# A change to a kernel

A Trainium2 kernel in raw Bass. Each change is traced through the code before it is run; then its result is given, and at the end why.

## The inputs

The reference program's inputs, by name, type and shape:

~~~text
x: float32 [12500, 128]
src: int32 [212500]
dst: int32 [212500]
edge_attr_128: float32 [212500, 128]
edge_weight: float32 [212500]
L0_gnn_W: float32 [128, 128]
L0_gnn_b: float32 [128]
L1_gnn_W1: float32 [128, 512]
L1_gnn_b1: float32 [512]
L1_gnn_W2: float32 [512, 128]
L1_gnn_b2: float32 [128]
L1_gnn_gamma: float32 [128]
L1_gnn_beta: float32 [128]
~~~

## The kernel

This version passes the check below. Parts that the changes do not touch are left out, as marked.

~~~python
import concourse.bass as bass
from concourse import mybir
from contextlib import ExitStack
F32 = mybir.dt.float32
I32 = mybir.dt.int32
ALU = mybir.AluOpType
ACT = mybir.ActivationFunctionType
AX = mybir.AxisListType
P = 128
COLS = 8
GROUP = COLS * P
HALF = 4
WIN = 128
# ... lines 14 to 19 stand in the diff
        self.edges = edge_attr.shape[0]
        self.hidden = w1.shape[1]
        assert self.feat == P and self.hidden % P == 0
        self.groups = 2 * -(-self.edges // (2 * GROUP))
        self.cols = self.groups * COLS
        self.pads = self.groups * GROUP - self.edges
        self.tail = self.edges - (self.groups - 1) * GROUP
        assert 0 < self.tail < GROUP
        self.rows = P * (-(-self.nodes // P) + 1)
        self.zero_repeats = next(n for n in range(10, 0, -1) if self.nodes % n == 0)
        self.spare_len = self.rows - self.nodes
        assert self.spare_len <= self.nodes // self.zero_repeats
        self.chunk = HALF * P
        self.chunks = -(-self.nodes // self.chunk)
        self.lag = self.groups // 2 - HALF * (self.chunks - 1)
        assert self.lag > 0
        assert self.chunks % DEPTH == 1
def allocator(nc, ctx, whole):
    sb = lambda name, shape, dt=F32: ctx.enter_context(nc.sbuf_tensor(name, shape, dt))
    ps = lambda name, shape: ctx.enter_context(nc.psum_tensor(name, shape, F32))
    sem = lambda name: whole.enter_context(nc.semaphore(name))
    return sb, ps, sem
class Kept:
    def __init__(self, nc, ctx, s):
        sb, _, self_sem = allocator(nc, ctx, ctx)
# ... lines 45 to 54 left out
        self.base = sb("base", [1, s.groups], I32)
# ... lines 56 to 63 left out
        self.beta = sb("beta_sb", [1, P])
        self.b_all = sb("b_all", [P, P])
        self.gamma_all = sb("gamma_all", [P, P])
        self.beta_all = sb("beta_all", [P, P])
        self.eps = sb("eps_sb", [P, 1])
        self.src_over = sb("src_over", [P, s.cols])
# ... lines 70 to 76 stand in the diff
    return table[s.nodes:s.rows, :].rearrange("r f -> (r f)").rearrange("(p c) -> p c", p=P)
def prepare(nc, s, kept, src, dst, weight, w, b, w1, b1, w2, b2, gamma, beta, x1_rows, tables):
    with ExitStack() as ctx:
        sb, ps, sem = allocator(nc, ctx, kept.whole)
        src_i = sb("src_i", [P, s.cols], I32)
        dst_i = sb("dst_i", [P, s.cols], I32)
        base_f = sb("base_f", [1, s.groups])
# ... lines 84 to 104 left out
        least = sb("least", [1, s.groups])
        early = sb("early", [1, s.groups])
# ... lines 107 to 117 left out
            sp.dma_start(kept.w2[:], w2.rearrange("(j p) f -> p j f", p=P)).then_inc(weights_loaded, 16)
            sp.dma_start(kept.b1[:], b1).then_inc(weights_loaded, 16)
            for row, vector in ((kept.b, b), (kept.b2, b2), (kept.gamma, gamma), (kept.beta, beta)):
                sp.dma_start(row[:], vector).then_inc(weights_loaded, 16)
            sp.wait_ge(weights_loaded, 16 * 9)
        @block.scalar
# ... lines 124 to 133 stand in the diff
            pool.memset(kept.ident[:], 0.0).then_inc(consts_set, 1)
            pool.memset(kept.ones[:], 1.0).then_inc(consts_set, 1)
            pool.memset(kept.eps[:], EPS).then_inc(consts_set, 1)
            pool.wait_ge(consts_set, 3)
            pool.affine_select(out=kept.ident[:], in_=kept.ident[:], compare_op=ALU.not_equal, fill=1.0,
                               base=0, pattern=[[-1, P]], channel_multiplier=1).then_inc(masks_ready, 1)
# ... lines 140 to 143 left out
            pool.iota(least[:].rearrange("p (j u) -> p j u", u=2), pattern=[[P, s.groups // 2], [0, 2]],
# ... lines 145 to 149 left out
        def _(dve):
# ... lines 151 to 162 left out
            dve.tensor_tensor(kept.rel[:, 0:s.cols].rearrange("p (g k) -> p g k", k=COLS),
                              kept.dst_f[:].rearrange("p (g k) -> p g k", k=COLS),
                              ps_base[:, 0:s.groups].unsqueeze(2).to_broadcast([P, s.groups, COLS]),
# ... lines 166 to 170 left out
            dve.tensor_tensor(under[:], under[:], over[:], ALU.add).then_inc(marks_joined, 1)
# ... lines 172 to 179 left out
            dve.scalar_tensor_tensor(out=kept.outside[:], in0=ps_count[0:1, 0:1], scalar=float(-s.pads),
                                     in1=early_count[:], op0=ALU.add, op1=ALU.add).then_inc(finished, 1)
# ... lines 182 to 184 left out
            dve.tensor_copy(kept.b_all[:], ps_gamma[:, 2 * P:3 * P]).then_inc(finished, 1)
# ... lines 186 to 189 left out
        def _(pe):
            pe.wait_ge(consts_set, 3)
            pe.wait_ge(base_ready, 1)
            pe.matmul(ps_base[:, 0:s.groups], kept.ones[0:1, :], base_f[:], start=True, stop=True).then_inc(base_spread, 1)
# ... lines 194 to 199 left out
def load_edge_group(sp, s, edge_attr, out, g, loaded, lots_loaded):
    if not isinstance(g, int) or g < s.groups - 1:
        rows = edge_attr[bass.ds(g * GROUP, GROUP), :].rearrange("(p k) f -> p (k f)", p=P)
        sp.dma_start(out, rows).then_inc(loaded, 16)
        return
    whole, part = divmod(s.tail, COLS)
    used = part * s.feat
# ... lines 207 to 209 left out
    if part:
        lots += [(out[whole:whole + 1, 0:used], last[whole * COLS:s.tail, :].rearrange("(p k) f -> p (k f)", k=part)),
                 (out[whole:whole + 1, used:], other[whole:whole + 1, used:])]
    filled = whole + (part > 0)
    lots += [(out[filled:P, :], other[filled:P, :])]
    for to, rows in lots:
        sp.dma_start(to, rows).then_inc(lots_loaded, 16)
    sp.wait_ge(lots_loaded, 16 * len(lots))
    sp.sem_inc(loaded, 16)
def general_edges(nc, s, kept, name, rows_from, gather_at, limit, scatter_at, edge_attr, table):
    with ExitStack() as ctx:
        sb, ps, sem = allocator(nc, ctx, kept.whole)
        index = sb(f"{name}_index", [P, 1], I32)
        rows = sb(f"{name}_rows", [P, P])
# ... lines 224 to 229 left out
        step = sb(f"{name}_step", [P, 1])
        target = sb(f"{name}_target", [P, 1], I32)
# ... lines 232 to 244 left out
        target_ready = sem(f"{name}_target_ready")
# ... lines 246 to 251 left out
        def _(sp):
            if edge_attr is not None:
                with sp.Fori(0, s.groups - 1) as g:
                    load_edge_group(sp, s, edge_attr, attr[:], g, attr_loaded, lots_loaded)
                    sp.wait_ge(value_ready, g * COLS + COLS)
                    passed(sp, kept)
                load_edge_group(sp, s, edge_attr, attr[:], s.groups - 1, attr_loaded, lots_loaded)
        @block.gpsimd
        def _(pool):
            with pool.Fori(0, s.groups) as g:
                for k in range(COLS):
                    n = g * COLS + (k + 1)
                    pool.wait_ge(index_ready, n)
                    passed(pool, kept)
                    pool.indirect_dma_start(rows[:], None, rows_from, bass.IndirectOffsetOnAxis(index[:, 0:1], 0)).then_inc(rows_gathered, 16)
                    pool.wait_ge(target_ready, n)
                    passed(pool, kept)
                    pool.wait_ge(summed_ready, n)
                    passed(pool, kept)
                    pool.indirect_dma_start(table, bass.IndirectOffsetOnAxis(target[:, 0:1], 0), summed[:], None,
                                            compute_op=ALU.add).then_inc(rows_added, 16)
                    pool.wait_ge(rows_added, n * 16)
                    passed(pool, kept)
        @block.vector
        def _(dve):
            with dve.Fori(0, s.groups) as g:
                if edge_attr is not None:
                    dve.wait_ge(attr_loaded, g * 16 + 16)
                    passed(dve, kept)
                for k in range(COLS):
                    n = g * COLS + (k + 1)
                    col = bass.ds(g * COLS + k, 1)
# ... lines 284 to 292 left out
                    dve.scalar_tensor_tensor(out=step[:], in0=kept.spare[:], scalar=to[:], in1=repeats[:],
                                             op0=ALU.subtract, op1=ALU.mult).then_inc(step_ready, 1)
                    dve.wait_ge(step_ready, n)
                    dve.tensor_tensor(target[:], step[:], to[:], ALU.add).then_inc(target_ready, 1)
                    dve.wait_ge(rows_gathered, n * 16)
                    if edge_attr is None:
                        dve.tensor_scalar(value[:], rows[:], kept.weight[:, col], None, ALU.mult).then_inc(value_ready, 1)
                    else:
                        dve.tensor_tensor(value[:], rows[:], attr[:, k * P:(k + 1) * P], ALU.add).then_inc(value_ready, 1)
                    dve.wait_ge(rows_added, n * 16)
                    passed(dve, kept)
        @block.tensor
        def _(pe):
            with pe.Fori(0, s.groups) as g:
                for k in range(COLS):
                    n = g * COLS + (k + 1)
                    pe.wait_ge(to_ready, n)
                    pe.matmul(ps_at[:, 0:P], to[:].to_broadcast([P, P]), kept.ident[:], start=True, stop=True).then_inc(at_spread, 1)
# ... lines 311 to 313 left out
        def _(act):
            with act.Fori(0, s.groups) as g:
# ... lines 316 to 319 left out
def scatter_edges(nc, s, kept, x, tables):
    halves = 2 * s.groups
    with ExitStack() as ctx:
        sb, ps, sem = allocator(nc, ctx, kept.whole)
# ... lines 324 to 330 left out
        target = sb("s_target", [P, 4, HALF], I32)
        mixed = sb("s_mixed", [P, 2, HALF, P])
        rows = sb("s_rows", [P, 4, HALF, P])
# ... lines 334 to 345 left out
        target_ready = sem("s_target_ready")
# ... lines 347 to 349 left out
        rows_ready = sem("s_rows_ready")
        turns = sem("s_turns")
        added = [sem(f"s_added{t}") for t in range(TABLES)]
        block = ctx.enter_context(nc.Block())
        def steps(engine, one):
            with engine.Fori(0, s.groups // 2) as j:
                for u in range(2):
                    for h in range(2):
                        one(j, u, h, j * 4 + (2 * u + h))
        @block.sync
        def _(sp):
            with sp.Fori(0, s.groups // 2) as j:
                for u in range(2):
                    sp.wait_ge(rows_summed, j * 4 + (2 * u + 2))
                    passed(sp, kept)
                    first = sp.value_load(kept.base[0:1, bass.ds(j * 2 + u, 1)], min_val=0, max_val=s.nodes - WIN)
                    sp.dma_start(window[:, u, :], x[bass.ds(first, WIN), :]).then_inc(window_loaded[u], 16)
        @block.tensor
        def _(pe):
            pe.sem_inc(mix_summed, 2)
            pe.sem_inc(rows_summed, 4)
            pe.sem_inc(at_spread, 1)
            def spread(n, i):
                pe.wait_ge(at_ready, n + 1)
                for t in range(HALF):
                    done = pe.matmul(ps_at[i][:, t * P:(t + 1) * P], at[:, i, t:t + 1].to_broadcast([P, P]),
                                     kept.ident[:], start=True, stop=True)
                done.then_inc(at_spread, 1)
            def one(j, u, h, n):
                pe.wait_ge(hot_ready, n * HALF + HALF)
                pe.wait_ge(same_ready, n + 2)
                for t in range(HALF):
                    done = pe.matmul(ps_mix[h][:, t * P:(t + 1) * P], hot[:, h, t, :], same[:, h, t, :],
                                     start=True, stop=True)
                done.then_inc(mix_summed, 1)
                spread(n + 1, 1 - h)
                if h == 0:
                    pe.wait_ge(window_loaded[u], j * 16 + 16)
                pe.wait_ge(rows_ready, n + 1)
                pe.wait_ge(mixed_ready, n + 1)
                for t in range(HALF):
                    done = pe.matmul(ps_rows[h][:, t * P:(t + 1) * P], mixed[:, h, t, :], window[:, u, :],
                                     start=True, stop=True)
                done.then_inc(rows_summed, 1)
            spread(0, 0)
            steps(pe, one)
        @block.vector
        def _(dve):
            dve.sem_inc(same_ready, 1)
            dve.tensor_copy(iota[:], kept.iota[:]).then_inc(iota_ready, 1)
            dve.wait_ge(iota_ready, 1)
            def one(j, u, h, n):
                q = 2 * u + h
                cols = bass.ds(n * HALF, HALF)
                dve.wait_ge(mix_summed, n + 1)
                for t in range(HALF):
                    col = bass.ds(n * HALF + t, 1)
                    dve.tensor_scalar(hot[:, h, t, :], iota[:], kept.rel[:, col], kept.weight[:, col],
                                      ALU.is_equal, ALU.mult).then_inc(hot_ready, 1)
                dve.wait_ge(at_spread, n + 2)
                for t in range(HALF):
                    dve.scalar_tensor_tensor(out=repeat[:, t, :], in0=ps_at[h][:, t * P:(t + 1) * P],
                                             scalar=kept.src_f[:, bass.ds(n * HALF + t, 1)], in1=kept.earlier[:],
                                             op0=ALU.is_equal, op1=ALU.mult, accum_out=repeats[:, t:t + 1]).then_inc(repeats_ready, 1)
                dve.tensor_tensor(same[:, h], ps_at[h][:].rearrange("p (t e) -> p t e", e=P),
                                  kept.src_f[:, cols].unsqueeze(2).to_broadcast([P, HALF, P]), ALU.is_equal).then_inc(same_ready, 1)
                dve.wait_ge(repeats_ready, n * HALF + HALF)
                dve.scalar_tensor_tensor(out=back[:], in0=repeats[:], scalar=1.0, in1=kept.src_over[:, cols],
                                         op0=ALU.min, op1=ALU.mult).then_inc(back_ready, 1)
                dve.wait_ge(turns, n * HALF + HALF)
                dve.wait_ge(back_ready, n + 1)
                dve.tensor_tensor(target[:, q], kept.src_f[:, cols], back[:], ALU.subtract).then_inc(target_ready, 1)
            steps(dve, one)
        @block.scalar
        def _(act):
            act.sem_inc(rows_ready, 2)
            def take(n, i):
                act.activation(at[:, i, :], kept.src_f[:, bass.ds(n * HALF, HALF)], ACT.Copy).then_inc(at_ready, 1)
            take(0, 0)
            def one(j, u, h, n):
                act.wait_ge(at_spread, n + 1)
                passed(act, kept)
                take(n + 1, 1 - h)
                act.wait_ge(rows_summed, n + 3)
                act.wait_ge(mix_summed, n + 3)
                act.activation(mixed[:, h], ps_mix[h][:].rearrange("p (t e) -> p t e", e=P), ACT.Copy).then_inc(mixed_ready, 1)
                act.wait_ge(rows_summed, n + 5)
                act.wait_ge(turns, n * HALF + HALF)
                act.activation(rows[:, 2 * u + h], ps_rows[h][:].rearrange("p (t f) -> p t f", f=P), ACT.Copy).then_inc(rows_ready, 1)
            steps(act, one)
        @block.gpsimd
        def _(pool):
# ... lines 442 to 462 stand in the diff
        sb, ps, sem = allocator(nc, ctx, kept.whole)
        index = sb("r_index", [P, 4, HALF], I32)
        rows = sb("r_rows", [P, 4, HALF, P])
        attr = sb("r_attr", [P, 2, COLS * P])
        hot = sb("r_hot", [P, 4, HALF, WIN])
        ps_sum = [ps(f"r_ps_sum{i}", [P, HALF * P]) for i in range(2)]
# ... lines 469 to 487 left out
        ps_out = ps("r_ps_out", [P, 4 * P])
# ... lines 489 to 502 left out
        def steps(engine, one, beside):
            def pair(j, block):
                for q in range(4):
                    one(j, q // 2, q % 2, j * 4 + q, (lambda: beside(q, *block)) if block else lambda: None)
            with engine.Fori(0, s.lag) as j:
                pair(j, None)
            with engine.Fori(s.lag, s.groups // 2) as j:
                i = j - s.lag
                pair(j, (i, i * P, i))
            left = -(-(s.nodes - (s.chunks - 1) * s.chunk) // P)
            for k in range(left):
                for q in range(4):
                    beside(q, s.groups // 2 - s.lag + k, s.nodes - (left - k) * P, s.chunks * HALF - left + k)
        @block.sync
        def _(sp):
            def load(g, u):
                sp.wait_ge(used, g * 2 + 2)
                passed(sp, kept)
                load_edge_group(sp, s, edge_attr, attr[:, u], g, attr_loaded[u], lots_loaded)
            with sp.Fori(0, s.groups // 2 - 1) as j:
                for u in range(2):
                    load(j * 2 + u, u)
            for u in range(2):
                load(s.groups - 2 + u, u)
        @block.gpsimd
        def _(pool):
            with pool.Fori(0, s.groups // 2) as j:
                for q in range(4):
                    n = j * 4 + q
                    pool.wait_ge(index_ready, n + 1)
                    passed(pool, kept)
                    pool.wait_ge(used, n + 1)
                    passed(pool, kept)
                    for t in range(HALF):
                        pool.indirect_dma_start(rows[:, q, t, :], None, x1_rows,
                                                bass.IndirectOffsetOnAxis(index[:, q, t:t + 1], 0)).then_inc(rows_gathered[q], 16)
        @block.tensor
        def _(pe):
            pe.sem_inc(used, 4)
            def one(j, u, h, n, beside):
                if h == 0:
                    pe.wait_ge(attr_loaded[u], j * 16 + 16)
                    pe.wait_ge(sums_added, j * 2 + (u + 1))
                pe.wait_ge(hot_ready, n * HALF + HALF)
                for t in range(HALF):
                    k = h * HALF + t
                    pe.matmul(ps_sum[u][:, 0:WIN], attr[:, u, k * P:(k + 1) * P], hot[:, 2 * u + h, t, :], start=k == 0, stop=False)
                pe.wait_ge(rows_gathered[2 * u + h], j * (16 * HALF) + 16 * HALF)
                for t in range(HALF):
                    done = pe.matmul(ps_sum[u][:, 0:WIN], rows[:, 2 * u + h, t, :], hot[:, 2 * u + h, t, :],
                                     start=False, stop=h == 1 and t == HALF - 1)
                done.then_inc(used, 1)
                beside()
            def beside(q, i, first, slot):
                if q == 0:
                    pe.wait_ge(sums_added, 2 * s.lag + 2 + i * 2 if not isinstance(i, int) else s.groups + 2)
                    for j in range(J):
                        done = pe.matmul(ps_hid[:, j * P:(j + 1) * P], kept.w1[:, j * P:(j + 1) * P], ut[:, bass.ds(first, P)],
                                         start=True, stop=True)
                    done.then_inc(hid_ready, 1)
                if q == 1:
                    pe.wait_ge(relu_ready, i * J + J)
                    for j in range(J):
                        pe.matmul(ps_out[:, 0:P], hid[:, j, :], kept.w2[:, j, :], start=j == 0, stop=False)
                    pe.matmul(ps_out[:, 0:P], kept.ones[0:1, :], kept.b2[:], start=False, stop=True).then_inc(mlp_ready, 1)
            steps(pe, one, beside)
        @block.scalar
        def _(act):
            def indices(n, q):
                act.activation(index[:, q, :], kept.src_f[:, bass.ds(n * HALF, HALF)], ACT.Copy).then_inc(index_ready, 1)
            def one(j, u, h, n, beside):
                act.wait_ge(used, n + 4)
                passed(act, kept)
                indices(n + 3, (2 * u + h + 3) % 4)
                beside()
            def beside(q, i, first, slot):
# ... lines 579 to 586 left out
                if q == 3:
                    act.wait_ge(y_ready, i + 1)
                    passed(act, kept)
                    if isinstance(i, int):
                        act.wait_ge(y_stored, 16 * i + 16)
                    act.dma_start(out[bass.ds(first, P), :], y[:]).then_inc(y_stored, 16)
            act.sem_inc(y_stored, 16)
            for n in range(3):
                indices(n, n)
            steps(act, one, beside)
            blocks = s.groups // 2 - s.lag + -(-(s.nodes - (s.chunks - 1) * s.chunk) // P)
            act.wait_ge(y_stored, 16 * blocks + 16)
        @block.vector
        def _(dve):
            dve.sem_inc(sums_added, 2)
            dve.memset(ut[:], 0.0).then_inc(sums_cleared, 1)
            def heat(n, q):
                for t in range(HALF):
                    col = bass.ds(n * HALF + t, 1)
                    dve.tensor_scalar(hot[:, q, t, :], iota, kept.rel[:, col], None, ALU.is_equal).then_inc(hot_ready, 1)
            def one(j, u, h, n, beside):
                dve.wait_ge(used, n + 3)
                heat(n + 2, (2 * u + h + 2) % 4)
                beside()
                if h == 1:
                    first = dve.value_load(kept.base[0:1, bass.ds(j * 2 + u, 1)], min_val=0, max_val=s.nodes - WIN)
                    into = ut[:, bass.ds(first, WIN)]
                    dve.wait_ge(sums_added, j * 2 + (u + 2))
                    passed(dve, kept)
                    dve.wait_ge(used, n + 5)
                    passed(dve, kept)
                    dve.tensor_tensor(into, into, ps_sum[u][:, 0:WIN], ALU.add).then_inc(sums_added, 1)
            def moments(k, i):
# ... lines 620 to 622 left out
                passed(dve, kept)
# ... lines 624 to 630 left out
            def beside(q, i, first, slot):
                own = x1_sb[:, bass.ds(slot, 1), :].rearrange("p t f -> p (t f)")
                if q == 2:
                    dve.wait_ge(mlp_ready, i + 1)
                    dve.tensor_tensor(val[:, 0, :], ps_out[:, 0:P], own, ALU.add).then_inc(val_ready[0], 1)
                    moments(0, i)
                if q == 3:
# ... lines 638 to 641 left out
                    dve.tensor_tensor(unit, unit, kept.beta_all[:], ALU.add).then_inc(shifted, 1)
                    dve.wait_ge(shifted, i + 1)
                    dve.tensor_tensor(val[:, 1, :], unit, own, ALU.add).then_inc(val_ready[1], 1)
                    moments(1, i)
                    dve.wait_ge(y_stored, i * 16 + 16)
                    passed(dve, kept)
# ... lines 648 to 650 left out
            heat(0, 0)
            heat(1, 1)
            dve.wait_ge(sums_cleared, 1)
            steps(dve, one, beside)
def first_norm(nc, s, kept, x, x1_sb, tables, x1_rows):
    T = len(tables)
# ... lines 657 to 663 stand in the diff
        both = sb("both1", [P, 2, HALF, 2])
        sd = sb("sd1", [P, 2, HALF])
        rsd = sb("rsd1", [P, 2, HALF])
# ... lines 667 to 673 stand in the diff
        biased = sem("biased")
        h_ready = sem("h_ready")
        stats_ready = sem("stats_ready1")
        both_ready = sem("both_ready1")
        sd_ready = sem("sd_ready1")
        rsd_ready = sem("rsd_ready1")
        x1_ready = sem("x1_ready")
        x1_stored = sem("x1_stored")
        block = ctx.enter_context(nc.Block())
        last = s.nodes - s.chunk
        def start(c):
            return last if isinstance(c, int) and c == s.chunks - 1 else c * s.chunk
        def rows(table, c):
            return table[bass.ds(start(c), s.chunk), :].rearrange("(t p) f -> p t f", p=P)
        def each(engine, ahead, one):
            ahead(0, 0)
            with engine.Fori(0, s.chunks // DEPTH) as j:
                for q in range(DEPTH):
                    ahead(j * DEPTH + (q + 1), (q + 1) % DEPTH)
                    one(j * DEPTH + q, q)
# ... lines 694 to 723 stand in the diff
            def summed(c, q):
                u = q % 2
                pe.wait_ge(part_loaded[q], (c - q) * (16 * T // DEPTH) + 16 * T)
                for t in range(HALF):
                    for k in range(T):
                        done = pe.matmul(ps_axt[u][:, t * P:(t + 1) * P], part[:, q, k, t, :], kept.ident[:],
                                         start=k == 0, stop=k == T - 1)
                done.then_inc(axt_summed, 1)
            def product(c, q):
                u = q % 2
                pe.wait_ge(axt_ready, c + 1)
                for t in range(HALF):
                    done = pe.matmul(ps_out[u][:, t * P:(t + 1) * P], axt[:, u, t * P:(t + 1) * P], kept.w[:], start=True, stop=True)
                done.then_inc(out_ready, 1)
            each(pe, summed, product)
        @block.scalar
        def _(act):
            def copied(c, q):
                u = q % 2
                act.wait_ge(out_ready, c + 1)
                act.wait_ge(axt_summed, c + 1)
# ... lines 745 to 747 left out
                act.wait_ge(both_ready, c * HALF + HALF)
                act.activation(sd[:, u, :], both[:, u, :, 1], ACT.Sqrt, bias=kept.eps[:]).then_inc(sd_ready, 1)
            each(act, copied, rooted)
        @block.vector
        def _(dve):
# ... lines 753 to 760 stand in the diff
                    dve.bn_stats(stats[:, u, t, :], h[:, u, t, :]).then_inc(stats_ready, 1)
                dve.wait_ge(stats_ready, c * HALF + HALF)
                passed(dve, kept)
                for t in range(HALF):
                    dve.bn_aggr(both[:, u, t, :], stats[:, u, t, :]).then_inc(both_ready, 1)
            def normed(c, q):
                u = q % 2
                dve.wait_ge(sd_ready, c + 1)
                dve.reciprocal(rsd[:, u, :], sd[:, u, :]).then_inc(rsd_ready, 1)
                dve.wait_ge(rsd_ready, c + 1)
                passed(dve, kept)
                for t in range(HALF):
# ... lines 773 to 795 stand in the diff
        sb, ps, sem = allocator(nc, ctx, kept.whole)
        hid = sb("hid", [P, J, s.chunk])
        h = sb("h2", [P, HALF, P])
        g = sb("g2", [P, HALF, P])
        y = sb("y2", [P, 2, HALF, P])
        stats = sb("stats2", [P, 2, HALF, 6])
# ... lines 802 to 805 left out
        ps_out = [ps(f"ps_mlp{i}", [P, s.chunk]) for i in range(2)]
# ... lines 807 to 809 left out
        h_ready = sem("h2_ready")
# ... lines 811 to 821 left out
        def start(c):
            return s.nodes - s.chunk if isinstance(c, int) and c == s.chunks - 1 else c * s.chunk
        def each(engine, one):
            with engine.Fori(0, s.chunks // 2) as j:
                one(j * 2, 0)
                one(j * 2 + 1, 1)
            one(s.chunks - 1, 0)
        @block.tensor
        def _(pe):
            def one(c, u):
                for j in range(J):
                    done = pe.matmul(ps_hid[j][:], kept.w1[:, j * P:(j + 1) * P], ut[:, bass.ds(start(c), s.chunk)],
                                     start=True, stop=True)
                    done.then_inc(hid_ready, 1)
                pe.wait_ge(relu_ready, c * J + J)
                for t in range(HALF):
                    for j in range(J):
                        pe.matmul(ps_out[u][:, t * P:(t + 1) * P], hid[:, j, t * P:(t + 1) * P], kept.w2[:, j, :],
                                  start=j == 0, stop=False)
                    done = pe.matmul(ps_out[u][:, t * P:(t + 1) * P], kept.ones[0:1, :], kept.b2[:], start=False, stop=True)
                done.then_inc(mlp_ready, 1)
            each(pe, one)
        @block.scalar
        def _(act):
            act.sem_inc(mlp_ready, 1)
            def one(c, u):
                act.wait_ge(mlp_ready, c + 1)
                for j in range(J):
                    act.wait_ge(hid_ready, c * J + (j + 1))
                    act.activation(hid[:, j, :], ps_hid[j][:], ACT.Relu, bias=kept.b1[:, j:j + 1]).then_inc(relu_ready, 1)
                for i in range(2):
                    act.wait_ge(both_ready[i], c * HALF + HALF)
                    act.activation(sd[:, i, :], both[:, i, :, 1], ACT.Sqrt, bias=kept.eps[:]).then_inc(sd_ready[i], 1)
            each(act, one)
        @block.vector
        def _(dve):
            def norm(i, c, u, value, out, done):
# ... lines 859 to 861 left out
                passed(dve, kept)
# ... lines 863 to 867 left out
                passed(dve, kept)
# ... lines 869 to 871 left out
            def one(c, u):
                own = x1_sb[:, bass.ds(c * HALF, HALF), :]
                dve.wait_ge(mlp_ready, c + 2)
                dve.tensor_tensor(h[:], ps_out[u][:].rearrange("p (t f) -> p t f", f=P), own, ALU.add).then_inc(h_ready, 1)
                dve.wait_ge(h_ready, c + 1)
                passed(dve, kept)
                norm(0, c, u, h, g, normed)
                dve.wait_ge(normed, c * HALF + HALF)
                dve.tensor_tensor(g[:], g[:], kept.gamma_all[:].unsqueeze(1).to_broadcast([P, HALF, P]), ALU.mult).then_inc(scaled, 1)
                dve.wait_ge(scaled, c + 1)
                dve.tensor_tensor(g[:], g[:], kept.beta_all[:].unsqueeze(1).to_broadcast([P, HALF, P]), ALU.add).then_inc(shifted, 1)
                dve.wait_ge(shifted, c + 1)
                dve.tensor_tensor(h[:], g[:], own, ALU.add).then_inc(joined, 1)
                dve.wait_ge(joined, c + 1)
                passed(dve, kept)
                dve.wait_ge(y_stored[u], (c - u) * 8 + 16)
                passed(dve, kept)
                norm(1, c, u, h, y[:, u], y_ready)
                dve.wait_ge(y_ready, c * HALF + HALF)
                passed(dve, kept)
            each(dve, one)
        @block.sync
        def _(sp):
            sp.sem_inc(y_stored[0], 16)
            sp.sem_inc(y_stored[1], 16)
            def one(c, u):
                sp.wait_ge(y_ready, c * HALF + HALF)
                passed(sp, kept)
                if isinstance(c, int):
                    sp.wait_ge(y_stored[1], 16 + 16 * (s.chunks // 2))
                sp.dma_start(out[bass.ds(start(c), s.chunk), :].rearrange("(t p) f -> p t f", p=P), y[:, u])\
                    .then_inc(y_stored[u], 16)
            each(sp, one)
            sp.wait_ge(y_stored[0], 16 + 16 * (s.chunks // 2 + 1))
            sp.wait_ge(y_stored[1], 16 + 16 * (s.chunks // 2))
def transposed_sums(nc, s, kept, u_table, ut):
    with ExitStack() as ctx:
        sb, ps, sem = allocator(nc, ctx, kept.whole)
        rows = sb("u_rows", [P, HALF, P])
# ... lines 911 to 915 left out
        def start(c):
            return s.nodes - s.chunk if isinstance(c, int) else c * s.chunk
        def each(engine, one):
            with engine.Fori(0, s.chunks - 1) as c:
                one(c)
            one(s.chunks - 1)
        @block.sync
        def _(sp):
            def one(c):
                sp.dma_start(rows[:], u_table[bass.ds(start(c), s.chunk), :].rearrange("(t p) f -> p t f", p=P)).then_inc(rows_loaded, 16)
                sp.wait_ge(copied, c + 1)
                passed(sp, kept)
            each(sp, one)
        @block.tensor
        def _(pe):
            def one(c):
                pe.wait_ge(rows_loaded, c * 16 + 16)
                for t in range(HALF):
                    done = pe.matmul(ps_t[:, t * P:(t + 1) * P], rows[:, t, :], kept.ident[:], start=True, stop=True)
                done.then_inc(turned, 1)
            each(pe, one)
        @block.vector
        def _(dve):
            def one(c):
                dve.wait_ge(turned, c + 1)
                passed(dve, kept)
                dve.tensor_copy(ut[:, bass.ds(start(c), s.chunk)], ps_t[:]).then_inc(copied, 1)
            each(dve, one)
            dve.wait_ge(copied, s.chunks)
def zero_spare_rows(nc, s, kept, tables):
    with ExitStack() as ctx:
        sb, ps, sem = allocator(nc, ctx, kept.whole)
        spare_zeroed = sem("spare_zeroed")
        block = ctx.enter_context(nc.Block())
        @block.sync
        def _(sp):
# ... lines 952 to 958 stand in the diff
        zeros = sb(f"{name}_zeros", [P, s.rows])
        zeros_set = sem(f"{name}_zeros_set")
        zeroed = sem(f"{name}_zeroed")
        block = ctx.enter_context(nc.Block())
        @block.vector
# ... lines 964 to 966 left out
        def _(sp):
            sp.wait_ge(zeros_set, 1)
            for table in tables:
                sp.dma_start(table.rearrange("(p c) f -> p (c f)", p=P), zeros[:]).then_inc(zeroed, 16)
            sp.wait_ge(zeroed, 16 * len(tables))
def gnn(nc, x, src, dst, edge_attr, weight, w, b, w1, b1, w2, b2, gamma, beta, out):
    s = Shapes(x, edge_attr, w1)
    scratch = lambda name: nc.dram_tensor(name, (s.rows, s.feat), F32, kind="Internal").ap()
    tables = [scratch(f"ax_part{t}") for t in range(TABLES)]
    x1_rows, u_table = scratch("x1_rows"), scratch("u_table")
    with ExitStack() as ctx:
        kept = Kept(nc, ctx, s)
        prepare(nc, s, kept, src, dst, weight, w, b, w1, b1, w2, b2, gamma, beta, x1_rows, tables)
        outside = lambda: nc.values_load(kept.outside[0:1, 0:1], min_val=0, max_val=s.edges)
        with nc.If(outside() > 0):
            zero_spare_rows(nc, s, kept, tables)
            general_edges(nc, s, kept, "g0", x, kept.dst_f, s.nodes - 1, kept.src_f, None, tables[0])
        with nc.Else():
            scatter_edges(nc, s, kept, x, tables)
        x1_sb = ctx.enter_context(nc.sbuf_tensor("x1_sb", [P, s.chunks * HALF, P], F32))
        first_norm(nc, s, kept, x, x1_sb, tables, x1_rows)
        ut = ctx.enter_context(nc.sbuf_tensor("ut", [P, s.nodes], F32))
        with nc.If(outside() > 0):
            zero_tables(nc, s, kept, "z1", [u_table])
            general_edges(nc, s, kept, "g1", x1_rows, kept.src_f, s.nodes, kept.dst_f, edge_attr, u_table)
            transposed_sums(nc, s, kept, u_table, ut)
            perceptron(nc, s, kept, ut, x1_sb, out)
        with nc.Else():
            gather_edges(nc, s, kept, x1_rows, edge_attr, ut, x1_sb, out)
def kernel(**inputs):
# ... lines 997 to 1000 left out
    groups = 2 * -(-e // (2 * GROUP))
    def columns(a, pad):
        full = np.full(groups * GROUP, pad, np.asarray(a).dtype)
        full[:e] = a
        return np.ascontiguousarray(full.reshape(groups, P, COLS).transpose(1, 0, 2).reshape(P, groups * COLS))
# ... lines 1006 to 1027 left out
~~~

## The check

Each version is built for the chip and then run in the instruction-level simulator with its race detector on. The run must end, and the outputs must be finite and agree with the reference within bounds. A version can fail by a data race, a semaphore race, a deadlock, NaN or inf, wrong values, a read of memory that it has not written, or a refusal by the build. The simulator fills memory that was never written with NaN and refuses most reads of bytes that still belong to an earlier tile. The race detector takes semaphore waits and drains, with what follows from them, as order. Queue order serves between TensorE's matmuls and transposes, except in the row-tile case below; on another engine it does not order a compute instruction's write after an earlier compute instruction's read, whatever the distance. It also counts as data races, when nothing orders them, two engines on one PSUM bank and 32-partition quadrant, reads included; two matmuls from different row tiles of one tiling mode into one bank and quadrant; and two Pool instructions in which different Q7 cores both read or both write the same 16 partitions, the cores being counted from each operand's start partition. A wait on an engine's compute instruction covers its earlier compute instructions. Most reads of SBUF or PSUM bytes last written under another tensor's name are refused, padding included.

## Change 1, to the kernel above

~~~diff
--- before.py
+++ after.py
@@ -14,6 +14,13 @@
 TABLES = 4
 DEPTH = 4
 EPS = 1e-5
+EARLY = 8
+def early_table(i):
+    for k in range(1, TABLES):
+        if i < 5 * k:
+            return i % k
+        i -= 5 * k
+    return TABLES - 1 - i % TABLES
 class Shapes:
     def __init__(self, x, edge_attr, w1):
         self.nodes, self.feat = x.shape
@@ -70,7 +77,7 @@
         self.zeros = sb("zeros_sb", [P, s.nodes // s.zero_repeats])
         self.turn = self_sem("turn")
         self.zeros_set = self_sem("zeros_set")
-        self.cleared = self_sem("cleared")
+        self.cleared = [self_sem(f"cleared{t}") for t in range(TABLES)]
 def passed(engine, kept):
     engine.sem_inc(kept.turn)
 def spare_rows(s, table):
@@ -124,10 +131,10 @@
         def _(act):
             act.wait_ge(kept.zeros_set, 1)
             act.dma_start(spare_rows(s, x1_rows), kept.zeros[:, 0:s.spare_len]).then_inc(rows_zeroed, 16)
-            for table in tables:
+            for t, table in enumerate(tables):
                 nodes = table[0:s.nodes, :].rearrange("r f -> (r f)").rearrange("(p r c) -> p r c", p=P, r=s.zero_repeats)
                 act.dma_start(nodes, kept.zeros[:].unsqueeze(1).to_broadcast([P, s.zero_repeats, s.nodes // s.zero_repeats]))\
-                   .then_inc(kept.cleared, 16)
+                   .then_inc(kept.cleared[t], 16)
             act.wait_ge(rows_zeroed, 16)
         @block.gpsimd
         def _(pool):
@@ -442,21 +449,34 @@
             pool.sem_inc(turns, 3 * HALF)
             for t in range(TABLES):
                 pool.dma_start(spare_rows(s, tables[t]), kept.zeros[:, 0:s.spare_len]).then_inc(added[t], 16)
-            pool.wait_ge(kept.cleared, 16 * TABLES)
-            def one(j, u, h, n):
-                q = 2 * u + h
+            def add(q, tile, t):
+                pool.indirect_dma_start(tables[t], bass.IndirectOffsetOnAxis(target[:, q, tile:tile + 1], 0), rows[:, q, tile, :],
+                                        None, compute_op=ALU.add).then_inc(added[t], 16)
+            adds = [1] * TABLES
+            for n in range(EARLY):
                 pool.wait_ge(rows_ready, n + 3)
-                passed(pool, kept)
                 pool.wait_ge(target_ready, n + 1)
-                passed(pool, kept)
-                for t in range(HALF):
-                    pool.wait_ge(added[t], n * 16 + 16)
+                for tile in range(HALF):
+                    t = early_table(n * HALF + tile)
+                    if adds[t] == 1:
+                        pool.wait_ge(kept.cleared[t], 16)
+                    pool.wait_ge(added[t], 16 * adds[t])
                     pool.sem_inc(turns, 1)
-                    pool.indirect_dma_start(tables[t], bass.IndirectOffsetOnAxis(target[:, q, t:t + 1], 0), rows[:, q, t, :],
-                                            None, compute_op=ALU.add).then_inc(added[t], 16)
-            steps(pool, one)
+                    add(n % 4, tile, t)
+                    adds[t] += 1
+            with pool.Fori(EARLY // 4, s.groups // 2) as j:
+                for q in range(4):
+                    n = j * 4 + q
+                    pool.wait_ge(rows_ready, n + 3)
+                    passed(pool, kept)
+                    pool.wait_ge(target_ready, n + 1)
+                    passed(pool, kept)
+                    for t in range(TABLES):
+                        pool.wait_ge(added[t], n * 16 + 16 * (adds[t] - EARLY))
+                        pool.sem_inc(turns, 1)
+                        add(q, t, t)
             for t in range(TABLES):
-                pool.wait_ge(added[t], 16 * (halves + 1))
+                pool.wait_ge(added[t], 16 * (halves - EARLY + adds[t]))
 def gather_edges(nc, s, kept, x1_rows, edge_attr, ut, x1_sb, out):
     J = s.hidden // P
     with ExitStack() as ctx:
@@ -657,7 +677,7 @@
     with ExitStack() as ctx:
         sb, ps, sem = allocator(nc, ctx, kept.whole)
         part = sb("part", [P, DEPTH, T, HALF, P])
-        xin = sb("xin", [P, 2, HALF, P])
+        xin = sb("xin", [P, DEPTH, HALF, P])
         axt = sb("axt", [P, 2, HALF * P])
         h = sb("h", [P, 2, HALF, P])
         stats = sb("stats1", [P, 2, HALF, 6])
@@ -667,7 +687,7 @@
         ps_axt = [ps(f"ps_axt{i}", [P, HALF * P]) for i in range(2)]
         ps_out = [ps(f"ps_out{i}", [P, HALF * P]) for i in range(2)]
         part_loaded = [sem(f"part_loaded{i}") for i in range(DEPTH)]
-        xin_loaded = [sem(f"xin_loaded{i}") for i in range(2)]
+        xin_loaded = [sem(f"xin_loaded{i}") for i in range(DEPTH)]
         axt_summed = sem("axt_summed")
         axt_ready = sem("axt_ready")
         out_ready = sem("out_ready")
@@ -694,30 +714,35 @@
             one(s.chunks - 1, 0)
         @block.sync
         def _(sp):
-            def load_parts(c, u):
+            def load_parts(c, q):
                 for t in range(T):
-                    sp.dma_start(part[:, u, t], rows(tables[t], c)).then_inc(part_loaded[u], 16)
-            def load_x(c, u):
-                sp.dma_start(xin[:, u % 2], rows(x, c)).then_inc(xin_loaded[u % 2], 16)
-            def step(c, u):
-                sp.wait_ge(axt_summed, c + 1)
+                    sp.dma_start(part[:, q, t], rows(tables[t], c)).then_inc(part_loaded[q], 16)
+            def load_x(c, q):
+                sp.dma_start(xin[:, q], rows(x, c)).then_inc(xin_loaded[q], 16)
+            def step(c, q):
+                if not isinstance(c, int) or c + DEPTH < s.chunks:
+                    sp.wait_ge(axt_summed, c + 1)
+                    passed(sp, kept)
+                    load_parts(c + DEPTH, q)
+                sp.wait_ge(x1_ready, c * HALF + HALF)
                 passed(sp, kept)
-                load_parts(c + DEPTH, u)
-                sp.wait_ge(h_ready, c + 1)
-                passed(sp, kept)
-                load_x(c + 2, u)
+                if isinstance(c, int) and c == s.chunks:
+                    sp.wait_ge(x1_stored, 16 * (c - 1))
+                sp.dma_start(rows(x1_rows, c - 1), x1_sb[:, bass.ds((c - 1) * HALF, HALF), :]).then_inc(x1_stored, 16)
+                if not isinstance(c, int) or c + DEPTH - 1 < s.chunks:
+                    load_x(c + (DEPTH - 1), (q + DEPTH - 1) % DEPTH)
             for c in range(DEPTH):
                 load_parts(c, c)
-                if c < 2:
-                    load_x(c, c)
-            if s.chunks > DEPTH + 1:
-                with sp.Fori(0, s.chunks // DEPTH - 1) as j:
+                load_x(c, c)
+            sp.wait_ge(axt_summed, 1)
+            load_parts(DEPTH, 0)
+            if s.chunks > 2 * DEPTH:
+                with sp.Fori(1, s.chunks // DEPTH - 1) as j:
                     for q in range(DEPTH):
-                        step(j * DEPTH + q, q)
-            step(s.chunks - 1 - DEPTH, 0)
-            for c in range(s.chunks - DEPTH, s.chunks - 2):
-                sp.wait_ge(h_ready, c + 1)
-                load_x(c + 2, c)
+                        step(j * DEPTH + (q + 1 - DEPTH), (q + 1) % DEPTH)
+            for c in range(max(1, s.chunks - 2 * DEPTH), s.chunks + 1):
+                step(c, c % DEPTH)
+            sp.wait_ge(x1_stored, 16 * s.chunks)
         @block.tensor
         def _(pe):
             pe.sem_inc(out_ready, 2)
@@ -753,8 +778,11 @@
             def moments(c, q):
                 u = q % 2
                 dve.wait_ge(biased, c + 1)
+                if not isinstance(c, int) or c > 0:
+                    dve.wait_ge(x1_ready, c * HALF)
+                    passed(dve, kept)
                 dve.wait_ge(out_ready, c + 3)
-                dve.tensor_tensor(h[:, u], ps_out[u][:].rearrange("p (t f) -> p t f", f=P), xin[:, u], ALU.add).then_inc(h_ready, 1)
+                dve.tensor_tensor(h[:, u], ps_out[u][:].rearrange("p (t f) -> p t f", f=P), xin[:, q], ALU.add).then_inc(h_ready, 1)
                 dve.wait_ge(h_ready, c + 1)
                 passed(dve, kept)
                 for t in range(HALF):
@@ -773,23 +801,18 @@
                     to = x1_sb[:, bass.ds(c * HALF + t, 1), :].rearrange("p t f -> p (t f)")
                     dve.tensor_scalar(to, h[:, u, t, :], both[:, u, t, 0:1], rsd[:, u, t:t + 1],
                                       ALU.subtract, ALU.mult).then_inc(x1_ready, 1)
+            dve.sem_inc(x1_ready, HALF)
             each(dve, moments, normed)
         @block.gpsimd
         def _(pool):
             def add_bias(c, q):
-                u = q % 2
-                pool.wait_ge(xin_loaded[u], (c - u) * 8 + 16)
+                pool.wait_ge(xin_loaded[q], (c - q) * (16 // DEPTH) + 16)
                 passed(pool, kept)
-                pool.tensor_tensor(xin[:, u], xin[:, u], kept.b_all[:].unsqueeze(1).to_broadcast([P, HALF, P]), ALU.add).then_inc(biased, 1)
-            def store(c, q):
-                u = q % 2
-                pool.wait_ge(x1_ready, c * HALF + HALF)
-                passed(pool, kept)
-                if isinstance(c, int):
-                    pool.wait_ge(x1_stored, 16 * c)
-                pool.dma_start(rows(x1_rows, c), x1_sb[:, bass.ds(c * HALF, HALF), :]).then_inc(x1_stored, 16)
-            each(pool, add_bias, store)
-            pool.wait_ge(x1_stored, 16 * s.chunks)
+                pool.tensor_tensor(xin[:, q], xin[:, q], kept.b_all[:].unsqueeze(1).to_broadcast([P, HALF, P]), ALU.add).then_inc(biased, 1)
+            add_bias(0, 0)
+            with pool.Fori(0, s.chunks // DEPTH) as j:
+                for q in range(DEPTH):
+                    add_bias(j * DEPTH + (q + 1), (q + 1) % DEPTH)
 def perceptron(nc, s, kept, ut, x1_sb, out):
     J = s.hidden // P
     with ExitStack() as ctx:
@@ -952,7 +975,8 @@
             for table in tables:
                 sp.dma_start(spare_rows(s, table), kept.zeros[:, 0:s.spare_len]).then_inc(spare_zeroed, 16)
             sp.wait_ge(spare_zeroed, 16 * len(tables))
-            sp.wait_ge(kept.cleared, 16 * len(tables))
+            for t in range(len(tables)):
+                sp.wait_ge(kept.cleared[t], 16)
 def zero_tables(nc, s, kept, name, tables):
     with ExitStack() as ctx:
         sb, ps, sem = allocator(nc, ctx, kept.whole)
~~~

### Trace

1. The diff, hunk by hunk.
- Constants: `EARLY = 8` and `early_table(i)`, a map from add number to table.
- `Kept`: `cleared` becomes four semaphores.
- `prepare`: each table's zeroing DMA increments its own `cleared[t]`.
- `scatter_edges`, Pool: the first 8 halves are unrolled, with tables taken from `early_table`; the loop starts at half 8; the wait constants use `adds`. Touches `target`, `rows`, `added`, `turns`, `cleared`.
- `first_norm`: `xin` and `xin_loaded` grow from 2 slots to 4.
- `first_norm`, SP: loads are rescheduled, and SP now also stores `x1_rows`.
- `first_norm`, DVE: a wait on `x1_ready`, a seed of HALF, and `xin[:, q]`.
- `first_norm`, Pool: only `add_bias` is left.
- `zero_spare_rows`: four waits on `cleared[t]`.

2. `cleared`: each semaphore gets one increment of 16, and each wait is for 16. In the scatter branch the wait runs when `adds[t] == 1`. Does every table have an early add? The map for i = 0..31 is:
- 0–4: table 0.
- 5–14: 0,1,0,1,0,1,0,1,0,1.
- 15–29: 0,1,2 five times.
- 30: i has become 0, so table 3. 31: table 2.
All four appear, so each table's zeroing is waited for before its first add. The spare rows are covered by `pool.wait_ge(added[t], 16 * adds[t])`, which is 16 at the first add.

3. Counts. Early adds per table are 15, 10, 6 and 1, so `adds` ends as 16, 11, 7, 2. At n = 8 the loop waits for `8*16 + 16*(adds[t]-8)`, that is 256, 176, 112 and 32: exactly the spare DMA plus the early adds. At n = 9 each is 16 more. The last wait, `16 * (halves - EARLY + adds[t])`, is the full total. Adds into one table stay serialized.

4. Slot reuse. `target` and `rows` have four slots, q = n % 4. Before writing the slot for half n, DVE and ACT both run `wait_ge(turns, n * HALF + HALF)`. Pool seeds `turns` with 12, so the wait means that 4n − 8 turns have passed: every add of half n − 3 has made its wait and its `pool.sem_inc(turns, 1)`. The slot's previous readers are the four adds of half n − 4. In the old code half n − 3 waited on all four tables, and each wait covered the add of half n − 4 on that table. Does the early map keep that?
- Half 0 (0,0,0,0) then half 1 (0,0,1,0): covered.
- Half 1 then half 2 (1,0,1,0): covered.
- Half 2 then half 3 (adds 12–15: 1,0,1,0): covered.
- Half 3 then half 4 (16–19: 1,2,0,1): covered.
- Half 4 then half 5 (20–23: 2,0,1,2): covered.
- Half 5 (2,0,1,2) then half 6 (24–27: 0,1,2,0): covered.
- Half 6 (0,1,2,0) then half 7 (28–31: 1,2,3,2): table 0 is absent from half 7.

5. Follow add 27: half 6, tile 3, slot 2, table 0. It reads `target[:, 2, 3:4]` and `rows[:, 2, 3, :]`. The next wait on `added[0]` after it is issued is in half 8, t = 0, for 256. By then `turns` has already reached 12 + 32 = 44 at add 31. Half 10 uses slot 2 again, and its wait is `turns >= 10*4+4 = 44`. So DVE may write `target[:, 2]` and ACT may write `rows[:, 2]` with no wait for add 27 to have finished.

6. Does another path order them? Half 10 on DVE also waits for `mix_summed`, `at_spread`, `repeats_ready` and `back_ready`, which come from PE and DVE. ACT waits for `rows_summed`, from PE. PE's `rows_ready` comes from ACT. Of these only `turns` carries anything from Pool's progress. Pool's waits in half 7 are `added[1]`, `added[2]`, `added[3]` with `cleared[3]`, `rows_ready` and `target_ready`. None counts add 27.

7. Add 31 waits for add 29, which Pool issued after add 27. Could that stand in? The Trainium skill's DMA page says that two DMAs through the same engine are not ordered, that nothing orders DMAs across the 16 engines, and that the completion semaphore is the order an author has. For descriptors on one engine's queue it grants that the earlier one has finished reading, but add 27 may use engines other than add 29's. `sp.wait_ge(x1_stored, 16 * (c - 1))` also treats stores from one issuer as needing a wait. So the write of slot 2 at half 10 is unordered with the read by add 27: a data race, on both `rows` and `target`.

8. `first_norm`, SP, with chunks = 4M + 1. The prelude loads parts and x for chunks 0–3, then part 4 into slot 0 after `axt_summed >= 1`. In the loop c = 4j + q − 3, so j = 1 gives 1..4 in slots 1, 2, 3, 0. The last looped c is 4M − 8 = chunks − 9, and the static range resumes at chunks − 8. Part c + 4 uses slot q after PE has summed chunk c. At c = chunks − 5 the last chunk is loaded with the static start.

9. `x1_ready` is seeded with 4, so `c * HALF + HALF` means chunks 0..c − 1 are normed. SP stores chunk c − 1 and then loads x for c + 3 into the slot of c − 1, which DVE has finished reading. At c = chunks it waits for 16·(chunks − 1), all earlier stores, before the overlapping last store; the final wait is 16·chunks.

10. DVE `moments(c)` waits for `c * HALF`: chunks through c − 2 are normed, so `h[:, u]` is free. For c = 1 the seed meets it. Pool at c = 4 waits 4·4 + 16 = 32 on slot 0, its second load. The last `add_bias` is chunk 4M.

11. Is there a cycle? Step c needs chunk c − 1 normed, which needs moments(c) and so x of c, already loaded by step c − 3. No cycle appears. `xin` grows by 4096 bytes per partition; some allocations are left out, so no total can be formed.

12. The rest closes on the printed lines. The one fault is the missing table 0 wait in half 7, which lets half 10 overwrite slot 2 under add 27. It needs no rare values, only a detector that takes waits as order. The doubt is whether the detector lets add 29's completion cover add 27. The forecast is a data race.

Verdict before the run: it fails with a data race (chance of passing: 24 in 100).

### Result

The version passed the check.

## Why change 1 passed

A near version failed with a data race:

~~~text
RaceCondition: Single-core race (core 0)
WRITE(h) without proper synchronization with prior op READ(h) which is DVE instruction #4616, but this WRITE is only synchronized with DVE instructions through #4615.
Prior Instruction I-1913 : DVE TensorScalarPtr out=[dt.float32@x1_sb_set:R[DVE_tmp_1911][[12800, 128], [1, 128]]] in=[dt.float32@h_set:[[1024, 128], [1, 128]], dt.float32@both1_set:[[16, 128], [1, 1]], dt.float32@rsd1_set:[[8, 128], [1, 1]]] op0=AluOpType.subtract reverse0=False op1=AluOpType.mult reverse1=False apply_transpose=False is_tensor_scalar_addr=False is_scalar_tensor_tensor=False is_tensor_tensor_scan=False negate_second_output=False  update:S[x1_ready]++1
[cut]
~~~

From that version to this one (the hunks that bear on the fault; 5 others are left out):

~~~diff
--- before.py
+++ after.py
@@ -705,5 +725,5 @@
                     passed(sp, kept)
                     load_parts(c + DEPTH, q)
-                sp.wait_ge(x1_ready, c * HALF)
+                sp.wait_ge(x1_ready, c * HALF + HALF)
                 passed(sp, kept)
                 if isinstance(c, int) and c == s.chunks:
@@ -759,4 +779,7 @@
                 u = q % 2
                 dve.wait_ge(biased, c + 1)
+                if not isinstance(c, int) or c > 0:
+                    dve.wait_ge(x1_ready, c * HALF)
+                    passed(dve, kept)
                 dve.wait_ge(out_ready, c + 3)
                 dve.tensor_tensor(h[:, u], ps_out[u][:].rearrange("p (t f) -> p t f", f=P), xin[:, q], ALU.add).then_inc(h_ready, 1)
@@ -779,4 +802,5 @@
                     dve.tensor_scalar(to, h[:, u, t, :], both[:, u, t, 0:1], rsd[:, u, t:t + 1],
                                       ALU.subtract, ALU.mult).then_inc(x1_ready, 1)
+            dve.sem_inc(x1_ready, HALF)
             each(dve, moments, normed)
         @block.gpsimd
~~~

The easiest place to break was `h`, which has two slots. `moments(c)` writes `h[:, u]`, last read by `normed(c - 2)`. In the old kernel Pool's `store` waited on `x1_ready` before the next `add_bias`, so `biased` carried that order to DVE. The change moves the stores to SP. The x rows of chunk c are now loaded at step c − 3, after norms only through chunk c − 4, so `biased` no longer covers chunk c − 2.

The new `dve.wait_ge(x1_ready, c * HALF)` restores it: with the seed of 4, reaching 4c means chunks 0 to c − 2 are normed. SP's threshold rises by HALF to match the seed. The near version lacks the wait and the seed. Its message names a WRITE of `h` against the READ by the `tensor_scalar` that increments `x1_ready`, #4616, synchronized only through #4615.

The deciding rule is the check's: queue order off TensorE does not order a compute instruction's write after an earlier compute instruction's read.

Slot 2 of `rows` and `target` also holds. Add 31 waits for add 29 before its `turns` increment, and add 27 is earlier on Pool's queue; the DMA page says that within one engine's queue a later descriptor's completion means the earlier one finished reading. That this is how the detector cleared it is likely, not shown by a message.

On a chip. No chip run of this version is shown, and a pass in the simulator leaves that open.

The trace in hindsight. Steps 5 to 7 ended in a false race, and step 12 repeats it as "The one fault". Step 6's "None counts add 27" is true of the counts alone, but `pool.wait_ge(added[t], 16 * adds[t])` before add 31 waits for add 29, issued later by Pool than add 27. The DMA page's sentence about an earlier descriptor's finished reading likely closes this, and step 7 cited it without applying it.

Step 7 did report the DMA page rightly: that page does not promise that an earlier write has landed, but says that within one engine's queue a later descriptor's completion means the earlier one finished reading. The hazard here is a read of `rows` and of `target`. If both adds spread alike over all 16 engines, the full increment covers the read of `rows`; that spread was not measured for these indirect adds. The `x1_stored` comparison concerned overlapping DRAM writes, so it proved nothing here.

Step 10 did close the `h` reuse with the right line, but did not note that moving Pool's `store` had removed the previous protection. The map, the counts 15, 10, 6 and 1, and the wait totals recount correctly.

To carry over. When a store that waits on a consumer moves to another engine, check which later waits inherited their order from it. When a slot's reuse rests on a DMA wait, separate an earlier DMA's finished reads from its finished writes before calling a race.
